# A change to a kernel

A Trainium2 kernel in raw Bass. Each change is traced through the code before it is run; then its result is given, and at the end why.

## The inputs

From the reference program:

~~~python
kernel_name = 'mk_adj_resnorm_d4_adj_r2_419e8f'
~~~

The reference program's inputs, by name, type and shape:

~~~text
x: float32 [64, 128, 256]
adj: float32 [64, 128, 128]
nodemask: bool [64, 128]
L0_gnn_W_qkv: float32 [256, 1536]
L0_gnn_W_out: float32 [512, 256]
L0_gnn_b_out: float32 [256]
L1_gnn_W1: float32 [512, 256]
L1_gnn_b1: float32 [512]
L1_gnn_gamma: float32 [512]
L1_gnn_beta: float32 [512]
L1_gnn_W2: float32 [256, 512]
L1_gnn_b2: float32 [256]
L2_gnn_Wv: float32 [256, 256]
L2_gnn_bv: float32 [256]
L2_gnn_aw: float32 [512, 1]
L2_gnn_ab: float32 [1]
L2_gnn_Wk: float32 [3, 256, 256]
L2_gnn_bk: float32 [3, 256]
L3_gnn_W: float32 [256, 512]
~~~

## The kernel

This version passes the check below. Parts that the changes do not touch are left out, as marked.

~~~python
from contextlib import ExitStack
import concourse.bass as bass
from concourse import mybir
F32 = mybir.dt.float32
F32R = mybir.dt.float32r
BF16 = mybir.dt.bfloat16
U8 = mybir.dt.uint8
ALU = mybir.AluOpType
ACT = mybir.ActivationFunctionType
AX_X = mybir.AxisListType.X
AX_XY = mybir.AxisListType.XY
P = 128
# ... lines 13 to 21 left out
def gnn_stack_kernel(nc, x, adj, nodemask, W_qkv, W_out, b_out, W1, b1, gamma, beta, W2, b2,
                     Wv, bv, aw, ab, Wk, bk, W3, out):
    NG, N, D = x.shape
    G = 2
    ITERS = NG // G
    DC = D // P
# ... lines 28 to 36 left out
    with ctx:
# ... lines 38 to 85 left out
        aT = pair("aT", [P, G, P])
# ... lines 87 to 92 left out
        xT0 = pair("xT0", [P, DC, G, P])
# ... lines 94 to 100 left out
        ys0 = at("ys0", [P, G, D])
        ysb = at("ysb", [P, G, D])
        x1 = at("x1", [P, G, D])
        x2 = at("x2", [P, G, D])
# ... lines 105 to 116 left out
        yv = at("yv", [P, G, D])
        yT = pair("yT", [P, G, D])
# ... lines 119 to 136 left out
        NORM0, NORMH, NORM1, NORM2, NORM3 = range(5)
        st = at("st", [P, 5, G, 6])
# ... lines 139 to 166 left out
        PS = ctx.enter_context(nc.psum_tensor("PS", [P, 8, 512], F32))
        bA, bB, bD, bC, bE, bP, bQ, bR = range(8)
        def sem(name):
            return ctx.enter_context(nc.semaphore(name))
        ld_wqkv, ld_wout, ld_w1, ld_w2, ld_w3, ld_wk, ld_vec, ld_mask, ld_gb = (
            sem(n) for n in ("ld_wqkv", "ld_wout", "ld_w1", "ld_w2", "ld_w3", "ld_wk", "ld_vec", "ld_mask", "ld_gb"))
        ident_ok = sem("ident_ok")
        pool_const = sem("pool_const")
        set_flat = sem("set_flat")
        set_maskf = sem("set_maskf")
        set_beta = sem("set_beta")
        set_prod = sem("set_prod")
        set_wji = sem("set_wji")
        set_pe = sem("set_pe")
        set_copy = sem("set_copy")
        set_hi = sem("set_hi")
        set_lo = sem("set_lo")
        set_small = sem("set_small")
        x_in, a_in, m_in, y_out = (sem(n) for n in ("x_in", "a_in", "m_in", "y_out"))
        (pe_adjT, pe_xT0, pe_qk, pe_D, pe_v, pe_vo, pe_DHT, pe_AT, pe_S, pe_PT, pe_PV, pe_OT, pe_y0) = (
            sem("pe_" + n) for n in ("adjT", "xT0", "qk", "D", "v", "vo", "DHT", "AT", "S", "PT", "PV", "OT", "y0"))
        (act_adjT, act_xT0, act_gate, act_qk, act_v, act_vo, act_DHT, act_AT, act_exp, act_PT, act_OT,
         act_gT, act_adjTb, act_mrow, act_mbc) = (
            sem("act_" + n) for n in ("adjT", "xT0", "gate", "qk", "v", "vo", "DHT", "AT", "exp", "PT", "OT",
                                        "gT", "adjTb", "mrow", "mbc"))
        (dve_xT0, dve_HT, dve_wone, dve_m33, dve_Be, dve_Dn, dve_DH, dve_vo, dve_sub, dve_O, dve_OT, dve_y0, dve_mv0,
         dve_deg, dve_x1) = (sem("dve_" + n) for n in ("xT0", "HT", "wone", "m33", "Be", "Dn", "DH", "vo", "sub", "O", "OT", "y0",
                                                "mv0", "deg", "x1"))
        (pool_resid0, pool_BHT, pool_gate, pool_gT, pool_rs0) = (
            sem("pool_" + n) for n in ("resid0", "BHT", "gate", "gT", "rs0"))
        (pe_ax, pe_h, pe_hT, pe_y1, pe_xT2, pe_Z01, pe_Z2, pe_si, pe_T1, pe_T2, pe_xT3, pe_Z3, pe_T3) = (
            sem("pe_" + n) for n in ("ax", "h", "hT", "y1", "xT2", "Z01", "Z2", "si", "T1", "T2", "xT3", "Z3", "T3"))
        (act_ax, act_relu, act_hT, act_xT2, act_Z01, act_Z2, act_E, act_Y, act_xT3, act_za, act_zb,
         act_u, act_aT, act_x1, act_al) = (
            sem("act_" + n) for n in ("ax", "relu", "hT", "xT2", "Z01", "Z2", "E", "Y", "xT3", "za", "zb", "u",
                                        "aT", "x1", "al"))
        (dve_ax, dve_hb, dve_mvh, dve_hT, dve_mv1, dve_xT2, dve_Z2, dve_sj, dve_al, dve_Y, dve_Yl, dve_o2,
         dve_mv2, dve_xT3, dve_zb, dve_o3, dve_mv3, dve_hn, dve_x2, dve_x3,
         dve_alw) = (
# ... lines 206 to 223 stand in the diff
            splits.append((raw[:, c, :, 0:2, :].rearrange("p h t d -> p t h d"), wqk[0][:, c], wqk[1][:, c], None,
                           (ld_wqkv, 16)))
        for c in range(DC):
            splits.append((raw[:, c, :, 2, :], wvo[0][:, c, 0:INNER].rearrange("p (h d) -> p h d", h=HEADS),
                           wvo[1][:, c, 0:INNER].rearrange("p (h d) -> p h d", h=HEADS), None, (ld_wqkv, 16)))
        SET_WVT, SET_W2T, SET_W1, SET_W3, SET_WVO, SET_BW, SET_MASK = 1, 2, 3, 4, 5, 6, 7
        FIRST_FROM_PSUM = len(splits)
        for c in range(DC):
            splits.append((PS[:, 2 + c, :], w1t[0][:, c], w1t[1][:, c], None, (set_pe, SET_W1)))
# ... lines 233 to 255 left out
        def set_up_done(eng):
            eng.wait_ge(set_hi, N_SPLITS)
            eng.wait_ge(set_lo, N_SPLITS)
            eng.wait_ge(set_copy, N_COPIES)
            eng.wait_ge(set_small, N_SMALL)
            eng.wait_ge(pool_const, 13)
        dve_past, pool_past = sem("dve_past"), sem("pool_past")
        def settle(eng):
            eng.sem_inc(dve_past if eng is nc.vector else pool_past, 1)
        block = ctx.enter_context(nc.Block())
        @block.sync
        def _(sp):
# ... lines 268 to 288 left out
            def store_group(j):
                sp.wait_ge(pool_out, j * G + G)
# ... lines 291 to 302 left out
        def _(pe):
# ... lines 304 to 346 left out
                                     start=(k == 0), stop=(k == HC - 1))
                last.then_inc(set_pe, 1)
                pe.wait_ge(set_maskf, 1)
                pe.transpose(PS[:, bA, 0:NG], maskf[:], ident[0:NG, 0:NG]).then_inc(set_pe, 1)
            def adjT_(i, j):
                pe.wait_ge(a_in, i * 16 + 16)
                if j is not None:
                    pe.wait_ge(dve_o2, j * G + 1)
# ... lines 355 to 367 stand in the diff
                bank = (bC, bD)[k % 2]
                if k == 0:
                    pe.wait_ge(act_xT0, i + 1)
                    pe.wait_ge(dve_xT0, i + 1)
                    pe.wait_ge(dve_O, i * G)
                if k == 1:
                    pe.wait_ge(dve_y0, i * G)
                if k >= 2:
                    pe.wait_ge(act_qk, i * 4 + k - 1)
                for m in range(2 * k, 2 * k + 2):
                    t, h = m // 4, 2 * (m % 4)
                    for c in range(DC):
                        last = mm3(PS[:, bank, (m % 2) * G * P:(m % 2 + 1) * G * P],
                                   both(wqk, A, c, t, slice(h, h + 2)), both(xT0, A, c),
                                   start=(c == 0), stop=(c == DC - 1))
                last.then_inc(pe_qk, 1)
            def D_(i):
                pe.wait_ge(act_adjT, i + 1)
# ... lines 386 to 391 left out
            def v_(i, g):
                bv_, bo_ = ((bB, bD), (bE, bC))[g]
                for c in range(DC):
                    last = mm3(PS[:, bv_, :], both(xT0, A, c, g), both(wvo, A, c, slice(0, INNER)),
# ... lines 396 to 398 left out
                for c in range(DC):
                    last = mm3(PS[:, bo_, 0:D], both(xT0, A, c, g), both(wvo, A, c, slice(INNER, INNER + D)),
# ... lines 401 to 413 left out
            def S_(i, t):
# ... lines 415 to 419 left out
                banks = ((bB, bD), (bC, bE))[t]
# ... lines 421 to 432 left out
            def PT_(i, t):
                pe.wait_ge(act_exp, i * G + t + 1)
                for h in range(HEADS):
                    last = pe.transpose(PS[:, (bB, bD)[h // 4], (h % 4) * P:(h % 4 + 1) * P], prob[:, t, h, :],
                                        ident[:])
                last.then_inc(pe_PT, 1)
            def PV_(i, t):
# ... lines 440 to 443 left out
                for slot in range(HEADS):
                    h = 2 * (slot % 4) + slot // 4
                    last = pe.matmul(PS[:, (bC, bE)[h // 4], (h % 4) * VX:(h % 4 + 1) * VX], probT[:, slot, :],
                                     vext[:, t, h, :], start=True, stop=True)
                last.then_inc(pe_PV, 1)
            def OT_(i, t, j):
                pe.wait_ge(dve_O, i * G + t + 1)
                if t == 0 and j is not None:
                    pe.wait_ge(act_E, j * 2 * G + 2 * G)
                for k in range(IC):
                    last = pe.transpose(PS[:, bP, k * P:(k + 1) * P], osb[:, 2 * k:2 * k + 2, :], ident[:])
                last.then_inc(pe_OT, 1)
            def W_(i, t):
                pe.wait_ge(act_OT, i * G + t + 1)
                pe.wait_ge(dve_OT, i * G + t + 1)
                if t == 0:
                    pe.wait_ge(pool_gT, i + 1)
                dst = PS[:, (bB, bD)[t], 0:D]
                for k in range(IC):
                    mm3(dst, both(oT, A, t, k), both(wout, A, k), start=(k == 0), stop=False)
                mm3(dst, both(gT, A, t), both(vo, A, t), start=False, stop=True).then_inc(pe_y0, 1)
            def ax_(j, g):
                pe.wait_ge(dve_x1, j * G + g + 1)
                pe.wait_ge(act_AT, j + 1)
                for c in range(DC):
                    last = pe.matmul(PS[:, (bP, bA)[g], c * P:(c + 1) * P], x1[:, g, c * P:(c + 1) * P], AT[:, g, :],
                                     start=True, stop=True)
                last.then_inc(pe_ax, 1)
            def h_(j, g):
                pe.wait_ge(act_ax, j * G + g + 1)
                pe.wait_ge(dve_ax, j * G + g + 1)
                for c in range(DC):
                    last = mm3(PS[:, (bR, bP)[g], :], both(axT, A, g, c), both(w1t, A, c),
                               start=(c == 0), stop=(c == DC - 1))
                last.then_inc(pe_h, 1)
            def hT_(j, g):
# ... lines 480 to 486 left out
            def y1_(j, g):
# ... lines 488 to 493 left out
            def xT_(j, src, ready, done):
                pe.wait_ge(ready, j * G + G)
                for c in range(DC):
                    for g in range(G):
                        last = pe.transpose(PS[:, bR, (c * G + g) * P:(c * G + g + 1) * P],
                                            src[:, g, c * P:(c + 1) * P], ident[:])
                last.then_inc(done, 1)
            def Z_(j, g, i):
# ... lines 502 to 504 left out
                elif i is not None:
# ... lines 506 to 515 left out
                pe.wait_ge(act_Z01, j * G + 1)
                for c in range(DC):
                    last = mm3(PS[:, bP, 0:G * P], both(wi, A, c), both(xT2, A, c), start=(c == 0), stop=(c == DC - 1))
                last.then_inc(pe_si, 1)
            def T1_(j, g):
                pe.wait_ge(dve_al, j + 1)
                pe.wait_ge(act_Z2, j * G + g + 1)
                pe.wait_ge(dve_Z2, j * G + g + 1)
                pe.wait_ge(act_Z01, j * G + g + 1)
# ... lines 525 to 531 stand in the diff
                pe.wait_ge(dve_xT3, j + 1)
                for c in range(DC):
                    last = mm3(PS[:, (bP, bA)[g], :], both(xT2, A, c, g), both(w3t, A, c),
                               start=(c == 0), stop=(c == DC - 1))
                last.then_inc(pe_Z3, 1)
            def T3_(j, g):
                pe.wait_ge(pool_aT, j + 1)
                pe.wait_ge(act_za, j * G + g + 1)
                pe.wait_ge(act_zb, j * G + g + 1)
                pe.wait_ge(dve_zb, j * G + g + 1)
                mm3(PS[:, (bQ, bE)[g], 0:D], both(aT, A, g), both(zb, A, g)).then_inc(pe_T3, 1)
            def group(i, j, n):
                F, B, L = i is not None, j is not None, n is not None
# ... lines 545 to 553 left out
                if B:
                    hT_(j, 0)
                    hT_(j, 1)
# ... lines 557 to 559 left out
                if B:
                    y1_(j, 0)
                    y1_(j, 1)
# ... lines 563 to 565 left out
                if B:
                    xT_(j, x2, dve_x2, pe_xT2)
                if F:
                    S_(i, 1)
                if B:
                    Z_(j, 0, i)
                if F:
                    PT_(i, 0)
                if B:
                    Z_(j, 1, i)
# ... lines 576 to 579 left out
                if B:
                    T1_(j, 0)
                    T1_(j, 1)
                if F:
                    OT_(i, 0, j)
                    PV_(i, 1)
                if B:
                    T2_(j, 0)
                    T2_(j, 1)
# ... lines 589 to 598 stand in the diff
                    qk_(n, 0)
                if B:
                    Z3_(j, 0)
                    Z3_(j, 1)
                    T3_(j, 0)
                if F:
                    ax_(i, 0)
                if L:
                    qk_(n, 1)
                if B:
                    T3_(j, 1)
                if F:
                    ax_(i, 1)
            set_up()
            set_up_done(pe)
            group(None, None, 0)
            group(0, None, 1)
            group(1, 0, 2)
            with pe.Fori(1, ITERS - 2) as j:
                group(j + 1, j, j + 2)
            group(ITERS - 1, ITERS - 2, None)
            group(None, ITERS - 1, None)
        @block.scalar
        def _(act):
            act.dma_start(mask8[:], nodemask).then_inc(ld_mask, 16)
# ... lines 624 to 633 left out
            copy = ACT.Copy
            def set_up():
                def move(dst, src, n):
                    act.wait_ge(set_pe, n)
                    act.activation(dst, src, copy).then_inc(set_copy, 1)
                for n, (src, hi, lo, factor, (ready, value)) in enumerate(splits):
# ... lines 640 to 643 left out
                    if factor is None:
                        act.activation(hi, src, copy).then_inc(set_hi, 1)
                    else:
                        act.wait_ge(ld_gb, 32)
                        act.activation(hi, src, copy, scale=factor).then_inc(set_hi, 1)
                move(bw_bc[:], PS[:, bR, 0:D], SET_BW)
                move(mask33[:], PS[:, bA, 0:NG], SET_MASK)
            def adjT_(i):
                act.wait_ge(pe_adjT, i + 1)
                act.wait_ge(act_adjTb, i)
# ... lines 654 to 660 stand in the diff
                act.activation(gate[:], adjT[:], ACT.Exp, scale=-1.0).then_inc(act_gate, 1)
            def mask_(i):
                act.wait_ge(m_in, i * 16 + 16)
                act.wait_ge(pe_S, i * G)
                act.wait_ge(pool_gate, i)
                for dst, a in ((mrow_l, 0), (mrow_r, 2)):
                    act.activation(dst[:].rearrange("p g n -> p (g n)"), mask_bc8[:], ACT.Identity,
                                   bias=mask_ab[:, a + 1:a + 2], scale=mask_ab[:, a:a + 1]).then_inc(act_mrow, 1)
                act.activation(mbc[:], mask_bc8[:], copy).then_inc(act_mbc, 1)
            def gT_(i):
                act.wait_ge(pool_gate, i + 1)
                act.activation(gT[0][:], gate[:], copy).then_inc(act_gT, 1)
            def carry(i):
                act.wait_ge(dve_al, i)
                act.wait_ge(pool_aT, i)
                act.activation(adjTb[:], adjT[:], copy).then_inc(act_adjTb, 1)
            def qk_(i, k):
                act.wait_ge(pe_qk, i * 4 + k + 1)
                act.activation(qk[:, 2 * k:2 * k + 2].rearrange("p m g n -> p (m g n)"),
                               PS[:, (bC, bD)[k % 2], :], copy).then_inc(act_qk, 1)
            def v_(i, g):
                bv_, bo_ = ((bB, bD), (bE, bC))[g]
                act.wait_ge(pe_v, i * G + g + 1)
                act.activation(vext[:, g, :, 0:DH], PS[:, bv_, :].rearrange("p (h d) -> p h d", h=HEADS), copy)\
# ... lines 685 to 687 left out
                act.activation(vo[0][:, g, :], PS[:, bo_, 0:D], copy, scale=m33[:, g:g + 1]).then_inc(act_vo, 1)
            def DHT_(i):
                act.wait_ge(pe_DHT, i + 1)
                act.activation(DHT[:].rearrange("p g n -> p (g n)"), PS[:, bA, 0:G * P], copy).then_inc(act_DHT, 1)
            def AT_(i):
                act.wait_ge(pe_AT, i + 1)
                act.activation(AT[:].rearrange("p g n -> p (g n)"), PS[:, bA, 0:G * P], copy).then_inc(act_AT, 1)
# ... lines 695 to 697 left out
            def PT_(i, t):
                act.wait_ge(pe_PT, i * G + t + 1)
                act.activation(probT[:].rearrange("p (b k) n -> p b (k n)", b=2), PS[:, bB:bD + 1, :], copy)\
                    .then_inc(act_PT, 1)
            def OT_(i, t):
                act.wait_ge(pe_OT, i * G + t + 1)
                act.activation(oT[0][:, t].rearrange("p k n -> p (k n)"), PS[:, bP, :], copy).then_inc(act_OT, 1)
            def u_(j, g):
                act.wait_ge(dve_Dn, j + 1)
                act.activation(resid[:, g], bw_bc[:], copy, scale=rA[:, g:g + 1]).then_inc(act_u, 1)
            def x1_(j, g):
                act.wait_ge(dve_x1, j * G + g + 1)
                act.activation(x1_twice[:, g], x1[:, g], copy, scale=2.0).then_inc(act_x1, 1)
            def aT_(j):
                act.wait_ge(pe_T3, j * G)
                act.wait_ge(act_adjTb, j + 1)
                act.activation(aT[0][:], adjTb[:], copy).then_inc(act_aT, 1)
            def ax_(j, g):
                act.wait_ge(pe_ax, j * G + g + 1)
                act.activation(axT[0][:, g].rearrange("p c n -> p (c n)"), PS[:, (bP, bA)[g], 0:D], copy)\
                    .then_inc(act_ax, 1)
# ... lines 719 to 721 left out
            def hT_(j, g):
                act.wait_ge(pe_hT, j * G + g + 1)
                act.activation(hT[0][:, g].rearrange("p k n -> p (k n)"), PS[:, (bQ, bR)[g], :], copy)\
                    .then_inc(act_hT, 1)
            def xT_(j, pe_done, done):
                act.wait_ge(pe_done, j + 1)
                act.activation(xT2[0][:].rearrange("p c g n -> p (c g n)"), PS[:, bR, :], copy).then_inc(done, 1)
            def Z01_(j, g):
                act.wait_ge(pe_Z01, j * G + g + 1)
                act.activation(z01[:, g].rearrange("p t d -> p (t d)"), PS[:, (bP, bR)[g], :], copy)\
                    .then_inc(act_Z01, 1)
            def Z2_(j, g):
                act.wait_ge(pe_Z2, j * G + g + 1)
                act.wait_ge(dve_sj, j * G + g + 1)
                act.activation(z2[0][:, g, 0:D], PS[:, (bQ, bA)[g], 0:D], copy).then_inc(act_Z2, 1)
            def E_(j, g):
                act.wait_ge(pe_si, j + 1)
                act.wait_ge(dve_sj, j * G + g + 1)
                src = PS[:, bP, g * P:(g + 1) * P]
                act.activation(e1[:, g], src, ACT.Exp, bias=sj[:, g, 0:1]).then_inc(act_E, 1)
                act.activation(e2[:, g], src, ACT.Exp, bias=sj[:, g, 1:2], scale=SLOPE).then_inc(act_E, 1)
            def al_(j):
                act.wait_ge(dve_alw, j + 1)
                act.activation(alT[0][:], al[:], copy).then_inc(act_al, 1)
            def Y_(j, g):
                act.wait_ge(dve_Y, j * G + g + 1)
                act.activation(yT[0][:, g], yv[:, g], copy).then_inc(act_Y, 1)
            def Z3_(j, g):
                act.wait_ge(pe_Z3, j * G + g + 1)
                act.activation(zb[0][:, g], PS[:, (bP, bA)[g], D:2 * D], copy).then_inc(act_zb, 1)
                act.activation(za[:, g], PS[:, (bP, bA)[g], 0:D], copy).then_inc(act_za, 1)
            def group(i, j, n):
                F, B, L = i is not None, j is not None, n is not None
# ... lines 755 to 768 left out
                if B:
                    aT_(j)
                    hT_(j, 0)
                if F:
                    DHT_(i)
                if B:
                    hT_(j, 1)
# ... lines 776 to 779 left out
                if B:
                    xT_(j, pe_xT2, act_xT2)
# ... lines 782 to 789 left out
                if B:
# ... lines 791 to 793 left out
                    Z01_(j, 1)
                    al_(j)
                if F:
                    PT_(i, 1)
                    OT_(i, 0)
                if B:
                    Y_(j, 0)
                    Y_(j, 1)
                if F:
# ... lines 803 to 810 stand in the diff
                    qk_(n, 0)
                if B:
                    Z3_(j, 0)
                    Z3_(j, 1)
                if F:
                    x1_(i, 0)
                    ax_(i, 0)
                if L:
                    qk_(n, 1)
                if F:
                    ax_(i, 1)
                    x1_(i, 1)
# ... lines 823 to 832 left out
        def _(dve):
            def f32(t):
                return t.bitcast(F32)
            def set_up():
# ... lines 837 to 844 left out
                def gate_vectors():
# ... lines 846 to 850 left out
                    dve.tensor_reduce(wji[:], prod[:], AX_X, ALU.add).then_inc(set_wji, 1)
# ... lines 852 to 854 left out
                    dve.tensor_reduce(bsum[:], bprod[:], AX_XY, ALU.add).then_inc(set_small, 1)
                    dve.wait_ge(set_small, 1)
                    dve.tensor_tensor(gate_c[:], bsum[:], ab_bc[:], ALU.add).then_inc(set_small, 1)
                    dve.tensor_reduce(bk_bc[:], bk_raw[:].rearrange("p k d -> p d k"), AX_X, ALU.add).then_inc(set_small, 1)
                for n, (src, hi, lo, factor, (ready, value)) in enumerate(splits):
# ... lines 860 to 862 left out
                        gate_vectors()
                    dve.wait_ge(set_hi, n + 1)
                    dve.wait_ge(ready, value)
                    if factor is None:
                        dve.tensor_tensor(lo, src, f32(hi), ALU.subtract).then_inc(set_lo, 1)
                    else:
                        dve.scalar_tensor_tensor(lo, src, factor, f32(hi), ALU.mult, ALU.subtract).then_inc(set_lo, 1)
            def low_part(lo, src, hi, hi_ready, value, done):
# ... lines 871 to 877 stand in the diff
                dve.wait_ge(scale_ready, value)
                dve.tensor_scalar(dst, src, mv[:, n, g, 0:1], rs[:, n, g, 1:2], ALU.subtract, ALU.mult)\
                    .then_inc(done, 1)
# ... lines 881 to 887 stand in the diff
                    dve.tensor_scalar(HT[:], adjT[:], 0.0, None, ALU.not_equal).then_inc(dve_HT, 1)
                    dve.tensor_copy(wone[:, :, 0:1], adjT[:, :, 0:1]).then_inc(dve_wone, 1)
                    dve.tensor_copy(m33[:], mask33[:, bass.ds(i * G, G)]).then_inc(dve_m33, 1)
                def counts():
                    dve.wait_ge(dve_HT, i + 1)
                    step.done(dve.tensor_reduce(cnt[:], HT[:], AX_X, ALU.add))
                    step.done(dve.tensor_scalar(cnt[:], cnt[:], 1.0, None, ALU.max))
                    dve.reciprocal(Be[:], cnt[:]).then_inc(dve_Be, 1)
                    dve.wait_ge(a_in, i * 16 + 16)
                    dve.tensor_reduce(degf[:], adj_in[:], AX_X, ALU.add).then_inc(dve_deg, 1)
                def Dn_():
                    dve.wait_ge(pe_D, i + 1)
                    step.done(dve.tensor_copy(dcol[:].rearrange("p g t -> p (g t)"), PS[:, bA, 0:2 * G]))
                    dve.tensor_scalar(dpos[:], dcol[:, :, 0], 0.0, None, ALU.is_gt).then_inc(dve_fstep, 1)
                    step.n += 1
                    step.done(dve.tensor_scalar(dsafe[:], dcol[:, :, 0], TINY, None, ALU.max))
                    step.done(dve.reciprocal(drec[:], dsafe[:]))
                    step.done(dve.tensor_tensor(Dn[:], drec[:], dpos[:], ALU.mult))
# ... lines 906 to 910 left out
                def vo_(g):
                    dve.wait_ge(act_vo, i * G + g + 1)
                    dve.scalar_tensor_tensor(vo[1][:, g], PS[:, (bD, bC)[g], 0:D], m33[:, g:g + 1], f32(vo[0][:, g]),
                                             ALU.mult, ALU.subtract).then_inc(dve_vo, 1)
                def scores(t):
                    dve.wait_ge(pe_S, i * G + t + 1)
                    return (PS[:, bB:bD + 1, :], PS[:, bC:bE + 1, :])[t].rearrange("p b (h n) -> p b h n", n=P)
                def max_(t):
                    s = scores(t)
                    step.done(dve.tensor_reduce(m8[:, t].rearrange("p (b h) -> p b h", b=2), s, AX_X, ALU.max))
                def sub_(t):
                    s = scores(t)
                    m = m8[:, t].rearrange("p (b h) -> p b h", b=2).unsqueeze(3).to_broadcast([P, 2, HEADS // 2, P])
                    dve.tensor_tensor(prob[:, t].rearrange("p (b h) n -> p b h n", b=2), s, m, ALU.subtract)\
                        .then_inc(dve_sub, 1)
                def O_(t):
                    dve.wait_ge(pe_PV, i * G + t + 1)
                    o = PS[:, bC:bE + 1, 0:HEADS // 2 * VX].rearrange("p b (h d) -> p b h d", d=VX)
                    step.done(dve.reciprocal(rl[:, t], o[:, :, :, DH]))
                    dve.tensor_tensor(osb[:].rearrange("p (b h) d -> p b h d", b=2), o[:, :, :, 0:DH],
                                      rl[:, t].unsqueeze(3).to_broadcast([P, 2, HEADS // 2, DH]), ALU.mult)\
                        .then_inc(dve_O, 1)
# ... lines 933 to 947 stand in the diff
                    low_part(axT[1][:, g].rearrange("p c n -> p (c n)"), PS[:, (bP, bA)[g], 0:D],
                             axT[0][:, g].rearrange("p c n -> p (c n)"), act_ax, j * G + g + 1, dve_ax)
                def hb_(g):
                    dve.wait_ge(pe_h, j * G + g + 1)
                    dve.tensor_tensor(hid[:, g], PS[:, (bR, bP)[g], :], b1_bc[:], ALU.add).then_inc(dve_hb, 1)
                def hstats_(g):
                    dve.wait_ge(act_relu, j * G + g + 1)
                    stats(step, hid[:, g], NORMH, g, dve_mvh)
                def hn_(g):
                    normalise(hid[:, g], hid[:, g], NORMH, g, pool_rsh, j * G + g + 1, dve_hn)
                def hT_(g):
                    low_part(hT[1][:, g].rearrange("p k n -> p (k n)"), PS[:, (bQ, bR)[g], :],
                             hT[0][:, g].rearrange("p k n -> p (k n)"), act_hT, j * G + g + 1, dve_hT)
                def y1_(g):
                    dve.wait_ge(pe_y1, j * G + g + 1)
                    dve.wait_ge(pool_resid1, j * G + g + 1)
                    dve.wait_ge(pool_out, j * G)
                    step.done(dve.tensor_tensor(ysb[:, g], PS[:, (bP, bQ)[g], 0:D], resid[:, g], ALU.add))
                    stats(step, ysb[:, g], NORM1, g, dve_mv1)
                def x2_(g):
                    normalise(x2[:, g], ysb[:, g], NORM1, g, pool_rs1, j * G + g + 1, dve_x2)
                def xT_(hi_ready, done):
                    low_part(xT2[1][:].rearrange("p c g n -> p (c g n)"), PS[:, bR, :],
                             xT2[0][:].rearrange("p c g n -> p (c g n)"), hi_ready, j + 1, done)
                def Z_(g):
                    s = PS[:, (bQ, bA)[g], D:D + 1]
                    dve.wait_ge(pe_Z2, j * G + g + 1)
                    step.done(dve.tensor_tensor(sj[:, g, 0:1], s, gate_c[:], ALU.add))
                    dve.tensor_scalar(sj[:, g, 1:2], sj[:, g, 0:1], SLOPE, None, ALU.mult).then_inc(dve_sj, 1)
                def z2_(g):
                    low_part(z2[1][:, g, 0:D], PS[:, (bQ, bA)[g], 0:D], z2[0][:, g, 0:D], act_Z2, j * G + g + 1,
                             dve_Z2)
                def al_():
                    dve.wait_ge(act_E, j * 2 * G + 2 * G)
                    step.done(dve.tensor_tensor(al[:], e1[:], e2[:], ALU.max))
                    dve.wait_ge(act_adjTb, j + 1)
                    dve.tensor_tensor(al[:], al[:], adjTb[:], ALU.mult).then_inc(dve_alw, 1)
                def all_():
                    dve.wait_ge(act_al, j + 1)
                    dve.wait_ge(dve_alw, j + 1)
                    dve.tensor_tensor(alT[1][:], al[:], f32(alT[0][:]), ALU.subtract).then_inc(dve_al, 1)
                def den_():
                    dve.wait_ge(pe_T1, j * G + G)
                    step.done(dve.tensor_scalar(den[:], PS[:, bQ:bR + 1, D], DEN_EPS, None, ALU.add))
                    step.done(dve.reciprocal(rden[:], den[:]))
                def Y_(g):
                    dve.wait_ge(act_Z01, j * G + g + 1)
                    b = (bQ, bR)[g]
# ... lines 996 to 1011 stand in the diff
                    step.done(dve.tensor_scalar(degb[:], degf[:], DEG_EPS, None, ALU.max))
                    step.done(dve.reciprocal(degb[:], degb[:]))
                def zb_(g):
                    dve.wait_ge(act_za, j * G + g + 1)
                    low_part(zb[1][:, g], PS[:, (bP, bA)[g], D:2 * D], zb[0][:, g], act_zb, j * G + g + 1, dve_zb)
                def o3_(g):
                    dve.wait_ge(pe_T3, j * G + g + 1)
                    dve.scalar_tensor_tensor(ysb[:, g], PS[:, (bQ, bE)[g], 0:D], degb[:, g:g + 1], za[:, g],
                                             ALU.mult, ALU.add).then_inc(dve_o3, 1)
# ... lines 1021 to 1034 stand in the diff
                if F:
                    incidence()
                if B:
                    hb_(1)
                    hstats_(0)
                    hstats_(1)
                    hn_(0)
                    hn_(1)
                if F:
                    Dn_()
                    vo_(0)
                if B:
                    hT_(0)
                    deg_()
                if F:
                    counts()
                if B:
                    hT_(1)
                if F:
                    vo_(1)
                if B:
                    y1_(0)
                    y1_(1)
                    x2_(0)
                    x2_(1)
                if F:
                    max_(0)
                if B:
                    xT_(act_xT2, dve_xT2)
                if F:
                    sub_(0)
                    max_(1)
                    sub_(1)
                if B:
                    Z_(0)
                    z2_(0)
                    Z_(1)
                    al_()
                    z2_(1)
                    all_()
                if F:
                    O_(0)
                if B:
                    den_()
                    Y_(0)
                    Y_(1)
# ... lines 1081 to 1108 stand in the diff
                    zb_(1)
                    o3_(0)
                if F:
                    back(i)[1](0)
                    back(i)[1](1)
                if B:
                    o3_(1)
                if F:
                    assert fstep.n == DVE_FSTEPS, fstep.n
                if B:
                    assert bstep.n == DVE_BSTEPS, bstep.n
# ... lines 1120 to 1129 left out
        def _(pool):
            def set_up():
# ... lines 1132 to 1151 left out
                for base in (0, DH):
                    for col, first in enumerate((BIG, -BIG, 0.0, 1.0)):
                        last = pool.memset(mask_ab[base:base + 1, col:col + 1], first)
                    last.then_inc(pool_const, 1)
            def scale(step, n, g, ready, value):
                pool.wait_ge(ready, value)
                step.done(pool.tensor_tensor(rs[:, n, g, 0:1], mv[:, n, g, 1:2], eps_c[:], ALU.add))
                return pool.tensor_tensor(rs[:, n, g, 1:2], rs[:, n, g, 0:1], mhalf[:], ALU.pow)
            def front(i):
                step = Steps(pool, pool_fstep, i, POOL_FSTEPS)
                def operator():
                    pool.wait_ge(dve_Be, i + 1)
                    settle(pool)
                    for g in range(G):
                        pool.tensor_scalar(BHT[:, g], HT[:, g], Be[:, g:g + 1], None, ALU.mult)\
                            .then_inc(pool_BHT, 1)
                def resid_():
                    pool.wait_ge(x_in, i * 16 + 16)
                    pool.tensor_tensor(ys0[:], xin[:], bout_bc[:].unsqueeze(1).to_broadcast([P, G, D]), ALU.add)\
                        .then_inc(pool_resid0, 1)
                def gate_():
                    pool.wait_ge(act_gate, i + 1)
                    pool.wait_ge(act_mbc, i + 1)
                    flat = gate[:].rearrange("p g n -> p (g n)")
                    step.done(pool.tensor_tensor(gate[:], gate[:], adjT[:], ALU.add))
                    pool.tensor_tensor(flat, flat, mbc[:], ALU.mult).then_inc(pool_gate, 1)
                def gT_():
                    pool.wait_ge(act_gT, i + 1)
                    pool.tensor_tensor(gT[1][:], gate[:], gT[0][:].bitcast(F32), ALU.subtract).then_inc(pool_gT, 1)
                def rs0_(t):
                    scale(step, NORM0, t, dve_mv0, i * G + t + 1).then_inc(pool_rs0, 1)
                return step, operator, resid_, gate_, gT_, rs0_
            def back(j):
                step = Steps(pool, pool_bstep, j, POOL_BSTEPS)
                def resid_(g):
                    pool.wait_ge(act_u, j * G + g + 1)
                    step.done(pool.tensor_tensor(resid[:, g], resid[:, g], b2_bc[:], ALU.add))
                    pool.wait_ge(act_x1, j * G + g + 1)
                    pool.tensor_tensor(resid[:, g], resid[:, g], x1_twice[:, g], ALU.add).then_inc(pool_resid1, 1)
                def rsh_(g):
                    scale(step, NORMH, g, dve_mvh, j * G + g + 1).then_inc(pool_rsh, 1)
                def rs1_(g):
                    scale(step, NORM1, g, dve_mv1, j * G + g + 1).then_inc(pool_rs1, 1)
                def rs2_(g):
                    scale(step, NORM2, g, dve_mv2, j * G + g + 1).then_inc(pool_rs2, 1)
                def out_(g):
                    step.done(scale(step, NORM3, g, dve_mv3, j * G + g + 1))
                    if g == 0:
                        pool.wait_ge(y_out, j * 16)
                    settle(pool)
                    pool.tensor_scalar(xout[:, g], ysb[:, g], mv[:, NORM3, g, 0:1], rs[:, NORM3, g, 1:2],
                                       ALU.subtract, ALU.mult).then_inc(pool_out, 1)
                def aT_():
                    pool.wait_ge(act_aT, j + 1)
                    pool.tensor_tensor(aT[1][:], adjTb[:], aT[0][:].bitcast(F32), ALU.subtract).then_inc(pool_aT, 1)
# ... lines 1207 to 1219 stand in the diff
                    resid_(0)
                    resid_(1)
                if F:
                    operator()
                    gate_()
                if B:
                    rs1_(0)
                    rs1_(1)
                if F:
                    gT_()
                    fresid_()
                if B:
# ... lines 1232 to 1237 stand in the diff
                    rs0_(0)
                    rs0_(1)
                if B:
                    out_(0)
                    out_(1)
                if F:
                    assert fstep.n == POOL_FSTEPS, fstep.n
                if B:
                    assert bstep.n == POOL_BSTEPS, bstep.n
# ... lines 1247 to 1276 left out
~~~

## The check

Each version is built for the chip and then run in the instruction-level simulator with its race detector on. The run must end, and the outputs must be finite and agree with the reference within bounds. A version can fail by a data race, a semaphore race, a deadlock, NaN or inf, wrong values, a read of memory that it has not written, or a refusal by the build. The simulator fills memory that was never written with NaN and refuses most reads of bytes that still belong to an earlier tile.

## Change 1, to the kernel above

~~~diff
--- before.py
+++ after.py
@@ -206,18 +206,22 @@
             sem("dve_" + n) for n in ("ax", "hb", "mvh", "hT", "mv1", "xT2", "Z2", "sj", "al", "Y", "Yl", "o2",
                                       "mv2", "xT3", "zb", "o3", "mv3", "hn", "x2", "x3",
                                       "alw"))
-        (pool_resid1, pool_rsh, pool_rs1, pool_rs2, pool_aT, pool_z0, pool_out) = (
-            sem("pool_" + n) for n in ("resid1", "rsh", "rs1", "rs2", "aT", "z0", "out"))
+        (pool_resid1, pool_rsh, pool_rs1, pool_rs2, pool_aT, pool_z0, pool_Yl, pool_out) = (
+            sem("pool_" + n) for n in ("resid1", "rsh", "rs1", "rs2", "aT", "z0", "Yl", "out"))
         dve_fstep, dve_bstep, pool_fstep, pool_bstep = (
             sem(n) for n in ("dve_fstep", "dve_bstep", "pool_fstep", "pool_bstep"))
         DVE_FSTEPS, DVE_BSTEPS, POOL_FSTEPS, POOL_BSTEPS = 7 + 3 * G, 5 + 8 * G, 1 + G, 6 * G
         class Steps:
             def __init__(self, eng, counter, i, per_group):
                 self.eng, self.counter, self.i, self.per_group, self.n = eng, counter, i, per_group, 0
-            def done(self, ins):
+            def count(self, ins):
                 self.n += 1
                 ins.then_inc(self.counter, 1)
-                self.eng.wait_ge(self.counter, self.i * self.per_group + self.n)
+                return self.n
+            def wait(self, n):
+                self.eng.wait_ge(self.counter, self.i * self.per_group + n)
+            def done(self, ins):
+                self.wait(self.count(ins))
         raw = wqkv_raw
         splits = []
         for c in range(DC):
@@ -355,13 +359,12 @@
                 for g in range(G):
                     last = pe.transpose(PS[:, bA, g * P:(g + 1) * P], adj_in[:, g, :], ident[:])
                 last.then_inc(pe_adjT, 1)
-            def xT0_(i, first):
+            def xT0_(i):
                 pe.wait_ge(x_in, i * 16 + 16)
-                if not first:
-                    pe.wait_ge(dve_y0, (i - 1) * G + 1)
+                pe.wait_ge(dve_O, i * G)
                 for c in range(DC):
                     for g in range(G):
-                        last = pe.transpose(PS[:, bB, (c * G + g) * P:(c * G + g + 1) * P],
+                        last = pe.transpose(PS[:, bE, (c * G + g) * P:(c * G + g + 1) * P],
                                             xin[:, g, c * P:(c + 1) * P], ident[:])
                 last.then_inc(pe_xT0, 1)
             def qk_(i, k):
@@ -525,7 +528,7 @@
                 mm3(PS[:, (bQ, bR)[g], 0:D + 2], both(alT, A, g), both(z2, A, g)).then_inc(pe_T1, 1)
             def T2_(j, g):
                 pe.wait_ge(act_Y, j * G + g + 1)
-                pe.wait_ge(dve_Yl, j * G + g + 1)
+                pe.wait_ge((dve_Yl, pool_Yl)[g], j + 1)
                 mm3(PS[:, (bA, bQ)[g], 0:D], both(alT, A, g), both(yT, A, g)).then_inc(pe_T2, 1)
             def Z3_(j, g):
                 pe.wait_ge(act_xT3, j + 1)
@@ -589,10 +592,12 @@
                 if F:
                     OT_(i, 1, j)
                     W_(i, 0)
+                if L:
+                    xT0_(n)
+                if F:
                     W_(i, 1)
                 if L:
                     adjT_(n, j)
-                    xT0_(n, not F)
                 if B:
                     xT_(j, x3, dve_x3, pe_xT3)
                 if L:
@@ -654,7 +659,7 @@
                 act.activation(adjT[:].rearrange("p g n -> p (g n)"), PS[:, bA, 0:G * P], copy).then_inc(act_adjT, 1)
             def xT0_(i):
                 act.wait_ge(pe_xT0, i + 1)
-                act.activation(xT0[0][:].rearrange("p c g n -> p (c g n)"), PS[:, bB, :], copy).then_inc(act_xT0, 1)
+                act.activation(xT0[0][:].rearrange("p c g n -> p (c g n)"), PS[:, bE, :], copy).then_inc(act_xT0, 1)
             def gate_(i):
                 act.wait_ge(act_adjT, i + 1)
                 act.wait_ge(pool_gT, i)
@@ -803,8 +808,8 @@
                     carry(i)
                     OT_(i, 1)
                 if L:
+                    xT0_(n)
                     adjT_(n)
-                    xT0_(n)
                 if B:
                     xT_(j, pe_xT3, act_xT3)
                 if L:
@@ -871,7 +876,9 @@
                 dve.wait_ge(hi_ready, value)
                 dve.tensor_tensor(lo, src, f32(hi), ALU.subtract).then_inc(done, 1)
             def stats(step, src, n, g, done):
-                step.done(dve.bn_stats(st[:, n, g], src))
+                aggregate(step, step.count(dve.bn_stats(st[:, n, g], src)), n, g, done)
+            def aggregate(step, counted, n, g, done):
+                step.wait(counted)
                 settle(dve)
                 dve.bn_aggr(mv[:, n, g], st[:, n, g]).then_inc(done, 1)
             def normalise(dst, src, n, g, scale_ready, value, done):
@@ -881,7 +888,7 @@
             def front(i):
                 step = Steps(dve, dve_fstep, i, DVE_FSTEPS)
                 def xT0_():
-                    low_part(xT0[1][:].rearrange("p c g n -> p (c g n)"), PS[:, bB, :],
+                    low_part(xT0[1][:].rearrange("p c g n -> p (c g n)"), PS[:, bE, :],
                              xT0[0][:].rearrange("p c g n -> p (c g n)"), act_xT0, i + 1, dve_xT0)
                 def incidence():
                     dve.wait_ge(act_adjT, i + 1)
@@ -933,15 +940,19 @@
                 def OT_(t):
                     low_part(oT[1][:, t].rearrange("p k n -> p (k n)"), PS[:, bP, :],
                              oT[0][:, t].rearrange("p k n -> p (k n)"), act_OT, i * G + t + 1, dve_OT)
+                counted = {}
                 def y0_(t):
                     dve.wait_ge(pe_y0, i * G + t + 1)
                     dve.wait_ge(pool_resid0, i + 1)
                     dve.tensor_tensor(ys0[:, t], PS[:, (bB, bD)[t], 0:D], ys0[:, t], ALU.add).then_inc(dve_y0, 1)
+                def bn0_(t):
                     dve.wait_ge(dve_y0, i * G + t + 1)
-                    stats(step, ys0[:, t], NORM0, t, dve_mv0)
+                    counted[t] = step.count(dve.bn_stats(st[:, NORM0, t], ys0[:, t]))
+                def mv0_(t):
+                    aggregate(step, counted[t], NORM0, t, dve_mv0)
                 def x1_(t):
                     normalise(x1[:, t], ys0[:, t], NORM0, t, pool_rs0, i * G + t + 1, dve_x1)
-                return step, xT0_, incidence, counts, Dn_, vo_, max_, sub_, O_, OT_, y0_, x1_
+                return step, xT0_, incidence, counts, Dn_, vo_, max_, sub_, O_, OT_, y0_, bn0_, mv0_, x1_
             def back(j):
                 step = Steps(dve, dve_bstep, j, DVE_BSTEPS)
                 def ax_(g):
@@ -996,16 +1007,23 @@
                     dve.scalar_tensor_tensor(yv[:, g], PS[:, b, 0:D], rden[:, g:g + 1], z01[:, g, 1], ALU.mult,
                                              ALU.add)\
                         .then_inc(dve_Y, 1)
-                def Yl_(g):
-                    low_part(yT[1][:, g], yv[:, g], yT[0][:, g], act_Y, j * G + g + 1, dve_Yl)
+                def Yl_():
+                    low_part(yT[1][:, 0], yv[:, 0], yT[0][:, 0], act_Y, j * G + 1, dve_Yl)
+                counted = {}
                 def o2_(g):
                     dve.wait_ge(pe_T2, j * G + g + 1)
                     dve.wait_ge(pool_z0, j * G + g + 1)
                     dve.scalar_tensor_tensor(ysb[:, g], PS[:, (bA, bQ)[g], 0:D], rden[:, g:g + 1], z01[:, g, 0],
                                              ALU.mult, ALU.add).then_inc(dve_o2, 1)
+                def y2_(g):
                     dve.wait_ge(dve_o2, j * G + g + 1)
-                    step.done(dve.scalar_tensor_tensor(ysb[:, g], ysb[:, g], 0.0, x2[:, g], ALU.max, ALU.add))
-                    stats(step, ysb[:, g], NORM2, g, dve_mv2)
+                    counted[g] = step.count(
+                        dve.scalar_tensor_tensor(ysb[:, g], ysb[:, g], 0.0, x2[:, g], ALU.max, ALU.add))
+                def bn2_(g):
+                    step.wait(counted[g])
+                    counted[g] = step.count(dve.bn_stats(st[:, NORM2, g], ysb[:, g]))
+                def mv2_(g):
+                    aggregate(step, counted[g], NORM2, g, dve_mv2)
                 def x3_(g):
                     normalise(x3[:, g], ysb[:, g], NORM2, g, pool_rs2, j * G + g + 1, dve_x3)
                 def deg_():
@@ -1021,14 +1039,14 @@
                     dve.wait_ge(dve_o3, j * G + g + 1)
                     step.done(dve.scalar_tensor_tensor(ysb[:, g], ysb[:, g], 0.0, x3[:, g], ALU.max, ALU.add))
                     stats(step, ysb[:, g], NORM3, g, dve_mv3)
-                return (step, ax_, hb_, hstats_, hn_, hT_, y1_, x2_, xT_, Z_, z2_, al_, all_, den_, Y_, Yl_, o2_, x3_, deg_, zb_,
+                return (step, ax_, hb_, hstats_, hn_, hT_, y1_, x2_, xT_, Z_, z2_, al_, all_, den_, Y_, Yl_, o2_, y2_, bn2_, mv2_, x3_, deg_, zb_,
                         o3_)
             def group(i, j, n):
                 F, B, L = i is not None, j is not None, n is not None
                 if F:
-                    fstep, _, incidence, counts, Dn_, vo_, max_, sub_, O_, fOT_, y0_, x1_ = front(i)
-                if B:
-                    (bstep, ax_, hb_, hstats_, hn_, hT_, y1_, x2_, xT_, Z_, z2_, al_, all_, den_, Y_, Yl_, o2_, x3_, deg_, zb_,
+                    fstep, _, incidence, counts, Dn_, vo_, max_, sub_, O_, fOT_, y0_, bn0_, mv0_, x1_ = front(i)
+                if B:
+                    (bstep, ax_, hb_, hstats_, hn_, hT_, y1_, x2_, xT_, Z_, z2_, al_, all_, den_, Y_, Yl_, o2_, y2_, bn2_, mv2_, x3_, deg_, zb_,
                      o3_) = back(j)
                 if B:
                     hb_(0)
@@ -1081,28 +1099,39 @@
                 if F:
                     fOT_(0)
                 if B:
-                    Yl_(0)
-                    Yl_(1)
+                    Yl_()
                 if F:
                     O_(1)
                 if B:
                     o2_(0)
+                    o2_(1)
+                    y2_(0)
                 if F:
                     fOT_(1)
                 if B:
-                    o2_(1)
+                    y2_(1)
+                    bn2_(0)
+                    bn2_(1)
+                    mv2_(0)
+                    mv2_(1)
+                if F:
+                    y0_(0)
+                    bn0_(0)
+                if B:
                     x3_(0)
-                if F:
-                    y0_(0)
-                if B:
-                    x3_(1)
                 if L:
                     front(n)[1]()
                 if B:
+                    x3_(1)
+                if F:
+                    mv0_(0)
+                if B:
                     xT_(act_xT3, dve_xT3)
                 if F:
                     y0_(1)
                     x1_(0)
+                    bn0_(1)
+                    mv0_(1)
                     x1_(1)
                 if B:
                     zb_(0)
@@ -1207,13 +1236,17 @@
                 def z0_(g):
                     pool.wait_ge(act_Z01, j * G + g + 1)
                     pool.tensor_tensor(z01[:, g, 0], z01[:, g, 0], bk_bc[:], ALU.add).then_inc(pool_z0, 1)
-                return step, resid_, rsh_, rs1_, rs2_, out_, aT_, z0_
+                def Yl_():
+                    pool.wait_ge(act_Y, j * G + 2)
+                    pool.tensor_tensor(yT[1][:, 1], yv[:, 1], yT[0][:, 1].bitcast(F32), ALU.subtract)\
+                        .then_inc(pool_Yl, 1)
+                return step, resid_, rsh_, rs1_, rs2_, out_, aT_, z0_, Yl_
             def group(i, j, n):
                 F, B = i is not None, j is not None
                 if F:
                     fstep, operator, fresid_, gate_, gT_, rs0_ = front(i)
                 if B:
-                    bstep, resid_, rsh_, rs1_, rs2_, out_, aT_, z0_ = back(j)
+                    bstep, resid_, rsh_, rs1_, rs2_, out_, aT_, z0_, Yl_ = back(j)
                 if B:
                     rsh_(0)
                     rsh_(1)
@@ -1232,6 +1265,7 @@
                     aT_()
                     z0_(0)
                     z0_(1)
+                    Yl_()
                     rs2_(0)
                     rs2_(1)
                 if F:
~~~

### Trace

1. The diff, in order.
- Semaphores: `pool_Yl` is added. `Steps.done` is split into `count` and `wait`.
- PE `xT0_`: bank bB becomes bE, and the wait becomes `dve_O >= i*G` instead of `dve_y0`.
- PE `T2_` waits on `(dve_Yl, pool_Yl)[g] >= j+1`.
- PE group: `xT0_(n)` moves between `W_(i,0)` and `W_(i,1)`, so it now precedes `adjT_(n,j)`.
- ACT: `xT0_` reads bE, and its group order becomes `xT0_(n)`, `adjT_(n)`.
- DVE: `stats` gains `aggregate`; the xT0 low part reads bE; `y0_` splits into `y0_`, `bn0_`, `mv0_`; `Yl_` covers g=0 only; `o2_` splits into `o2_`, `y2_`, `bn2_`, `mv2_`; the group is reordered.
- Pool: `Yl_` is new for g=1, placed after `z0_(1)`.

2. Step counts. Front: 2 (counts) + 5 (Dn) + 2 (max) + 2 (O) + 2 (bn0) = 13 = 7+3*2. Back: al 1, den 2, deg 2, plus 8 per g (hstats, y1 add, stats 1, Z, y2, bn2, o3 max, stats 3) = 21 = 5+16. `bn2_(0)` waits for the number of `y2_(0)`, with `y2_(1)` possibly outstanding. Both increments come from the Vector queue, which the Trainium skill's TensorE page calls strict FIFO, so the lower value is always the earlier instruction. Asserts and waits hold.

3. Vector read-after-write. `y2_(1)` waits `dve_o2 >= j*G+2`; `bn2_(1)` waits for `counted[1]` of `y2_(1)`; `mv2_(1)` waits for the replaced number, that of its `bn_stats`. `bn0_(0)` waits `dve_y0 >= i*G+1`, and `mv0_(0)` waits for its count. `settle` still stands before `bn_aggr`. Each consumer has its producer's wait.

4. Pool `Yl_`: who writes what it reads? `yv[:, 1]` comes from DVE `Y_(1)` and `yT[0][:, 1]` from ACT `Y_(j,1)`. `act_Y >= j*G+2` covers both, since ACT waited on `dve_Y`. All operands are SBUF, and the form matches `aT_`. PE `T2_(j,1)` needs `pool_Yl >= j+1`: j=0 gives 1, j=1 gives 2, the last gives ITERS. `dve_Yl` also rises once a group, so g=0 matches.

5. Can the next trip overwrite these bytes early? DVE `Y_(1)` of j+1 follows `o2_(1)` of j, which waited on `pe_T2`, itself behind `pool_Yl`. The next ACT and Pool writes of yT follow that `dve_Y`. The chain closes.

6. bE under xT0. For n=1, `dve_O >= 2` means `O_(1)` of group 0 has read bC and bE. The next writer in a B group is `T3_(j,1)`, after `qk_(n,0)`, whose waits on `act_xT0` and `dve_xT0` at n+1 cover both readers. In the first group `dve_O >= 0` passes, and PE has already waited in `set_up_done`.

7. bB lost its xT0 wait on `y0_(0)`. The next bB writer is `v_(n,0)`; `qk_(n,1)` comes before it with `dve_y0 >= n*G`, and covers bD too. Closed.

8. Deadlock? DVE `y0_(0)` needs `W_(i,0)`, which needs `act_OT` and `dve_OT` at i*G+1, both earlier. `W_(i,1)` needs `fOT_(1)`, which is before `y0_(0)`. DVE xT0 needs ACT xT0, which needs PE `xT0_(n)`, which needs `O_(1)` and the x load. The SP load lines are left out. `x1_(0)` needs `rs0_(0)`, behind `rs2_(1)`; `mv2_(1)` and `mv0_(0)` precede. The printed lines show no cycle.

9. The swap on ACT: what did `act_xT0` prove before? ACT ran `adjT_(n)` and then `xT0_(n)`, so PE's `act_xT0 >= n+1` in `qk_(n,0)` also proved that the ACT read `PS[:, bA, 0:G * P]` of adjT was over. Now ACT runs `xT0_(n)` first, and that semaphore says nothing about adjT. Which PE instruction next writes bA?

10. Middle trip, `group(2, 1, 3)`: PE `adjT_(3,1)` writes bA, then `Z3_(1,1)` writes bA. `Z3_` waits `act_xT3 >= j+1`; ACT `xT_(j, pe_xT3, act_xT3)` follows `adjT_(n)`, so the read is ordered. `ax_(2,1)` comes later still. Closed for B groups.

11. First trips, `group(0, None, 1)`: B is false, so there is no xT3 and no Z3. PE issues `xT0_(1)`, `W_(0,1)`, `adjT_(1,None)` into bA, `qk_(1,0)`, `ax_(0,0)` into bP, `qk_(1,1)`, then `ax_(0,1)` into `(bP, bA)[1]` = bA. The waits after adjT are:
- `qk_(1,0)`: `act_xT0 >= 2`, `dve_xT0 >= 2`, `dve_O >= 2`
- `qk_(1,1)`: `dve_y0 >= 2`
- `ax_(0,0)`: `dve_x1 >= 1`, `act_AT >= 1`
- `ax_(0,1)`: `dve_x1 >= 2`, `act_AT >= 1`

12. Could one of them imply `act_adjT >= 2`? `act_xT0 = 2` precedes adjT on ACT. `act_AT = 1` is from earlier in the group. `dve_x1 = 2` rests on `pool_rs0`, `dve_mv0`, `dve_y0`, `pe_y0` and, by DVE order, on `act_xT0`; DVE waits on `act_adjT >= 2` only in the next group's `incidence`. Apart from its own step counter, Pool `rs0_` waits on `dve_mv0` alone. The printed waits of `qk_` and `ax_` are whole. So the ACT read of bA in `adjT_(1)` and the PE write of bA in `ax_(0,1)` have no order between them. The unprinted lines 654 to 658 of ACT `adjT_` could only delay the read. The same bank and quadrants are touched, which the Trainium skill's PSUM page names as a collision when it happens at once.

13. `group(None, None, 0)`: after `adjT_(0)` no `ax_` follows, and `D_(0)` waits `act_adjT >= 1`. Only `group(0, None, 1)` is open.

14. Forecast: numbers would likely survive, because `ax_(0,1)` is issued well after the ACT copy could finish, but no semaphore orders the pair. A detector that goes by ordering should report bA between ACT `adjT_(1)` and PE `ax_(0,1)`. No other fault was found.

Verdict before the run: it fails with a data race (chance of passing: 10 in 100).

### Result

The version failed with a data race.

~~~text
PsumBankConflict: PSUM bank conflict (core 0): PE WRITE(PS) and the earlier Activation READ(PS) both use PSUM bank 0, partitions 0-31, and nothing orders them: the earlier instruction is Activation instruction #61 and engine PE is only synchronized with Activation instructions through #60.
Prior Instruction I-1982 : ACT Activation wait:S[act_adjTb]>=1 out=[dt.float32@adjT_87_set:[[256, 128], [1, 256]]] in=[dt.float32@PS_set:[[4096, 128], [1, 256]], 0, 1, 0] func=ActivationFunctionType.Copy  update:S[act_adjT]++1
Current Instruction I-571 :  PE Matmult wait:S[act_AT]>=1 out=[dt.float32@PS_set:[[4096, 128], [1, 128]]] in=[dt.float32@AT_98_set+128:[[256, 128], [1, 128]], dt.float32@x1_114_set+256:[[512, 128], [1, 128]]] start_tensor_calc=True stop_tensor_calc=True tile_size=(128, 128) tile_position=(0, 0) 
~~~

## Trying a fix

Steps 11 and 12 found this fault. The message's bank 0 is `bA`; Activation #61 is the read in `adjT_(1)`, whose `act_adjT` increment PE never awaited before `ax_(0, 1)`, only `act_AT` at 1. PE needs `act_adjT >= n + 1`, guarded by `L` because the last forward group has no next adjT.

~~~diff
--- before.py
+++ after.py
@@ -611,4 +611,5 @@
                 if L:
                     qk_(n, 1)
+                    pe.wait_ge(act_adjT, n + 1)
                 if B:
                     T3_(j, 1)
~~~

The new wait follows the ACT read of `bA` and stands before `ax_(i, 1)`, so the pair is ordered. PE issues `adjT_(n, j)` earlier, and before the change `qk_(n, 0)` already waited behind ACT `adjT_(n)`, so a deadlock is unlikely. The count n + 1 is reached once per group, and the next increment needs a later `pe_adjT`. The remaining risk is another race that this first report hid. Chance of passing: 87 in 100.

The patched version passed the check.

The pass confirms that ordering the `bA` pair suffices for the check; the patched version was not run on a chip. The patch cures the fault and keeps the whole change. In groups with B the wait adds nothing new, as `act_xT3` already implies it. It could also stand in `ax_` for g == 1, but only if it is left out of the last forward group, where no next `adjT_` would ever raise the count. "only `act_AT` at 1" is false: `ax_(0, 1)` also waits for `dve_x1` at 2, and PE had waited for `act_xT0` at 2 in `qk_(1, 0)`.

## Why change 1 failed

The deciding rule, in the Trainium skill's PSUM page and the message, is that two engines on one bank and quadrant need an order. Before the change, ACT ran `adjT_(n)` first. ScalarE is strict FIFO in the skill, so the `act_xT0` wait of `qk_(n, 0)` also proved the adjT read done. On a chip an overlap raises `PSUM_COLLISION` and can corrupt the read. Whether this pair would overlap on a chip was not measured.

The trace in hindsight. The forecast was right, and by the real cause. Steps 9, 11 and 12 decided it.

Step 12 has a false remark: "The unprinted lines 654 to 658 of ACT `adjT_`". The diff prints them: line 654 is the activation itself and `def xT0_` follows, so `adjT_` is complete with its waits on `pe_adjT` and `act_adjTb`. The finding does not depend on it.

Step 14's "numbers would likely survive" is a timing guess, not run. The counts 13 and 21 in step 2 recount correctly. The pass of the patched version, which adds only the `act_adjT` wait, leaves no simulator objection to the bE, Pool `Yl_` and step-count doubts.

To carry over. When two instructions on one engine swap places, list every wait on the semaphore of the one that used to be last and ask what it also proved about the other. Check this in the prologue trips too, where the guarded blocks that carry other waits are absent.
